# A change to a kernel

A Trainium2 kernel in Tile. Each change is traced through the code before it is run; then its result is given, and at the end why.

## The inputs

From the reference program:

~~~python
kernel_name = 'mk_seq_preln_d1_jaxref_r8_923712'
_drawn_inputs = setup_inputs
def setup_inputs(seed: int=0):
    np.random.seed(seed)
    _w = jnp.asarray
    def _L0_attn_setup():
        import jax, jax.numpy as jnp
        import numpy as np
        D_MODEL = 128
        D_STATE = 16
        D_CONV = 4
        EXPAND = 2
        D_INNER = EXPAND * D_MODEL
        DT_RANK = (D_MODEL + 15) // 16
        BATCH = 2
        SEQLEN = 256
        key = jax.random.key(seed)
        ks = jax.random.split(key, 8)
        s = lambda k, shape, scale: jax.random.normal(k, shape, dtype=jnp.float32) * scale
        return {'x': s(ks[0], (BATCH, SEQLEN, D_MODEL), 1.0), 'W_in': s(ks[1], (D_MODEL, 2 * D_INNER), D_MODEL ** (-0.5)), 'conv_w': s(ks[2], (D_INNER, 1, D_CONV), 0.3), 'conv_b': jnp.zeros((D_INNER,), dtype=jnp.float32), 'W_x': s(ks[3], (D_INNER, DT_RANK + 2 * D_STATE), D_INNER ** (-0.5)), 'W_dt': s(ks[4], (DT_RANK, D_INNER), 2.0 * DT_RANK ** (-0.5)), 'b_dt': s(ks[5], (D_INNER,), 0.1), 'A_log': jnp.log(jnp.tile(jnp.arange(1, D_STATE + 1, dtype=jnp.float32), (D_INNER, 1))), 'D': jnp.ones((D_INNER,), dtype=jnp.float32), 'W_out': s(ks[6], (D_INNER, D_MODEL), D_INNER ** (-0.5))}
    _L0_attn_in = _L0_attn_setup()
    def _L0_ffn_setup():
        import jax, jax.numpy as jnp
        import numpy as np
        B, T, C = (4, 256, 128)
        E, FF, TOPK = (8, 256, 2)
        key = jax.random.key(seed)
        k1, k2, k3, k4 = jax.random.split(key, 4)
        s_in = 1.0 / np.sqrt(C)
        s_ff = 1.0 / np.sqrt(FF)
        return {'x': jax.random.normal(k1, (B, T, C), dtype=jnp.float32), 'gate_w': jax.random.normal(k2, (E, C), dtype=jnp.float32) * s_in, 'w1': jax.random.normal(k3, (E, FF, C), dtype=jnp.float32) * s_in, 'w2': jax.random.normal(k4, (E, C, FF), dtype=jnp.float32) * s_ff}
    _L0_ffn_in = _L0_ffn_setup()
    _d = {'L0_attn_x': _L0_attn_in['x'], 'L0_attn_W_in': _L0_attn_in['W_in'], 'L0_attn_conv_w': _L0_attn_in['conv_w'], 'L0_attn_conv_b': _L0_attn_in['conv_b'], 'L0_attn_W_x': _L0_attn_in['W_x'], 'L0_attn_W_dt': _L0_attn_in['W_dt'], 'L0_attn_b_dt': _L0_attn_in['b_dt'], 'L0_attn_A_log': _L0_attn_in['A_log'], 'L0_attn_D': _L0_attn_in['D'], 'L0_attn_W_out': _L0_attn_in['W_out'], 'L0_ffn_gate_w': _L0_ffn_in['gate_w'], 'L0_ffn_w1': _L0_ffn_in['w1'], 'L0_ffn_w2': _L0_ffn_in['w2']}
    _x0 = _d['L0_attn_x']
    _d['L0_attn_x'] = jax.random.normal(jax.random.fold_in(jax.random.key(seed), 1), (32, 256, 128), dtype=_x0.dtype)
    del _x0
    return _d
def setup_inputs(seed=0):
    import zlib
    import numpy as np
    out = dict(_drawn_inputs(seed))
    spreads = {'L0_attn_conv_b': (0.0, 0.1), 'L0_attn_D': (1.0, 0.2)}
    factors = {'L0_attn_b_dt': 3.332}
    for name, (base, spread) in spreads.items():
        noise = np.random.default_rng([zlib.crc32(name.encode()), seed]).standard_normal(out[name].shape)
        drawn = base * np.exp(spread * noise) if base else spread * noise
        out[name] = jnp.asarray(drawn.astype(out[name].dtype))
    for name, factor in factors.items():
        out[name] = (out[name] * factor).astype(out[name].dtype)
    return out
~~~

## The kernel

This version passes the check below. Lines that stand in the diff are not repeated here, as marked.

~~~python
from contextlib import ExitStack
import concourse.bass as bass
import concourse.tile as tile
from concourse import mybir
# ... lines 5 to 10 stand in the diff
P = 128
BPT = 2
L = 256
TOK = BPT * L
Q = TOK // P
DI = 256
DC = DI // P
NS = 16
NP = NS // 2
RK = 8
KC = 4
PADL = 4
E = 8
FF = 256
# ... lines 25 to 38 stand in the diff
    tc: tile.TileContext,
    x: bass.AP,
    w_in: bass.AP,
    conv_w: bass.AP,
    conv_b: bass.AP,
    w_x: bass.AP,
    w_dt: bass.AP,
    b_dt: bass.AP,
    a_log: bass.AP,
    d_skip: bass.AP,
    w_out: bass.AP,
    gate_t: bass.AP,
    w1_t: bass.AP,
    w2_t: bass.AP,
    out: bass.AP,
):
    nc = tc.nc
    NT = x.shape[0] // TOK
    PSUM = bass.MemoryType.PSUM
    DRAM = bass.MemoryType.DRAM
    cp = ctx.enter_context(tc.tile_pool(name="const", bufs=1))
    pw = ctx.enter_context(tc.tile_pool(name="pw", bufs=2))
    ps_y = ctx.enter_context(tc.tile_pool(name="ps_y", bufs=1, space=PSUM))
    ps_u = ctx.enter_context(tc.tile_pool(name="ps_u", bufs=1, space=PSUM))
    ps_d = ctx.enter_context(tc.tile_pool(name="ps_d", bufs=1, space=PSUM))
    ps_w = ctx.enter_context(tc.tile_pool(name="ps_w", bufs=4, space=PSUM))
# ... lines 65 to 284 stand in the diff
            y = d["y"] = ps_y.tile([P, Q, P], F32, tag="y", name=f"y_{i}_{c}")
# ... lines 286 to 302 stand in the diff
                    start=False,
# ... lines 304 to 322 stand in the diff
                    po[:, q, :],
                    d["yt", c][:, q * P : (q + 1) * P],
                    wo_sb[:, c, :],
# ... lines 326 to 383 stand in the diff
                    pe[:, q, :],
                    hs[:, f, q * P : (q + 1) * P],
                    w2_sb[:, e, f, :],
# ... lines 387 to 394 stand in the diff
                )
            nc.gpsimd.tensor_tensor(x2, x2, sc, ALU.add)
        else:
            for q in range(Q):
# ... lines 399 to 479 stand in the diff
    L0_attn_conv_w,
    L0_attn_conv_b,
    L0_attn_W_x,
    L0_attn_W_dt,
    L0_attn_b_dt,
    L0_attn_A_log,
    L0_attn_D,
    L0_attn_W_out,
    L0_ffn_gate_w,
    L0_ffn_w1,
    L0_ffn_w2,
):
    import numpy as np
    import concourse.bacc as bacc
    from concourse.bass_utils import run_bass_kernel_spmd
    def per_channel(a):
        a = np.asarray(a)
        return np.moveaxis(a.reshape((DC, P) + a.shape[1:]), 0, 1)
    arrays = {
        "x": np.asarray(L0_attn_x).reshape(-1, P),
        "w_in": np.asarray(L0_attn_W_in),
        "conv_w": np.asarray(L0_attn_conv_w).reshape(DI, KC).T,
        "conv_b": per_channel(L0_attn_conv_b),
        "w_x": np.asarray(L0_attn_W_x),
        "w_dt": np.asarray(L0_attn_W_dt),
        "b_dt": np.asarray(L0_attn_b_dt).reshape(1, DI),
        "a_log": per_channel(L0_attn_A_log),
        "d_skip": per_channel(L0_attn_D),
        "w_out": np.asarray(L0_attn_W_out),
        "gate_t": np.asarray(L0_ffn_gate_w).T,
        "w1_t": np.transpose(np.asarray(L0_ffn_w1), (2, 0, 1)),
        "w2_t": np.transpose(np.asarray(L0_ffn_w2).reshape(E, P, FC, P), (3, 0, 2, 1)),
    }
    arrays = {f"in_{k}": np.ascontiguousarray(v) for k, v in arrays.items()}
    nc = bacc.Bacc("TRN2", target_bir_lowering=False, num_devices=1)
    args = [
        nc.dram_tensor(k, v.shape, mybir.dt.from_np(v.dtype), kind="ExternalInput").ap()
        for k, v in arrays.items()
    ]
    o = nc.dram_tensor("out", arrays["in_x"].shape, F32, kind="ExternalOutput").ap()
    with tile.TileContext(nc) as tc:
        mamba_moe_kernel(tc, *args, o)
    r = run_bass_kernel_spmd(nc, [arrays], core_ids=[0])
    return r.results[0]["out"].reshape(np.shape(L0_attn_x))
~~~

## The check

Each version is built for the chip and then run in the instruction-level simulator with its race detector on. The run must end, and the outputs must be finite and agree with the reference within bounds. A version can fail by a data race, a semaphore race, a deadlock, NaN or inf, wrong values, a read of memory that it has not written, or a refusal by the build. The simulator fills memory that was never written with NaN and refuses most reads of bytes that still belong to an earlier tile. Tile gives a tile its slot at its first write; tiles of one tag take their slots in the order in which the code first writes them, while other ready work may be reordered; a deadlock over slots is found when the kernel is built.

## Change 1, to the kernel above

~~~diff
--- before.py
+++ after.py
@@ -5,6 +5,7 @@
 from concourse.masks import make_identity
 from concourse._compat import with_exitstack
 F32 = mybir.dt.float32
+F32R = mybir.dt.float32r
 AF = mybir.ActivationFunctionType
 ALU = mybir.AluOpType
 AX = mybir.AxisListType
@@ -25,14 +26,23 @@
 FC = FF // P
 EPS = 1e-5
 STEPS = DC * NP
-BIG = 3.0e38
+DT0 = 2 * NS
+ONE = DT0 + RK
+HR = 64
+EXP_SET = "natural_log_exp_and_others"
 NDA = 9
 NB = 4
-NC_ = 5
-SILU_AT = 4
-EXP_AT = 10
-MOE_ACT = (1, 4, 6)
-NSMALL = 1.0e-38
+NC_ = 4
+NH = 3
+NHS = 8
+ON_ACT = (0, 1, 2, 7)
+T_YSUM, T_INPUT, T_SCAN = 0.0, 0.1, 0.55
+DECAYS_AT = {
+    0: -2.0, 1: -1.8, 2: -1.0, 3: -0.8, 4: 0.0, 5: 0.2, 6: 1.0, 7: 1.2, 8: 2.3,
+    9: 3.0, 10: 3.2, 11: 4.6, 12: 4.8, 13: 12.0, 14: 13.0, 15: 13.2,
+}
+IN_AT = (21.5, 22.5, 23.5, 24.3, 24.7, 25.3, 25.7, 26.5)
+OUT_AT = (26.7, 27.6, 28.6, 29.6, 30.6, 31.6, 32.6, 33.6)
 @with_exitstack
 def mamba_moe_kernel(
     ctx: ExitStack,
@@ -65,220 +75,273 @@
     dram = ctx.enter_context(tc.tile_pool(name="dram", bufs=2, space=DRAM))
     xq = x.rearrange("(n q p) d -> n p q d", q=Q, p=P)
     oq = out.rearrange("(n q p) d -> n p q d", q=Q, p=P)
-    def load_x(i, name):
-        t = pw.tile([P, Q, P], F32, tag="x", name=f"x_{name}{i}", bufs=3)
-        nc.sync.dma_start(out=t, in_=xq[i])
-        return t
-    x_first = load_x(0, "a")
-    w_in_sb = cp.tile([P, 2 * DI], F32, name="w_in_sb")
-    nc.sync.dma_start(out=w_in_sb, in_=w_in)
-    wc_sb = cp.tile([P, KC, DI], F32, name="wc_sb")
-    nc.sync.dma_start(out=wc_sb, in_=conv_w.unsqueeze(0).to_broadcast([P, KC, DI]))
-    DT0 = 2 * NS
-    NR = DT0 + RK + 1
-    wx_sb = cp.tile([P, DC, NR], F32, name="wx_sb")
-    nc.gpsimd.memset(wx_sb[:, :, NR - 1 :], 0.0)
-    wx_v = w_x.rearrange("(c p) n -> p c n", p=P)
-    nc.sync.dma_start(out=wx_sb[:, :, :DT0], in_=wx_v[:, :, RK:])
-    nc.sync.dma_start(out=wx_sb[:, :, DT0 : DT0 + RK], in_=wx_v[:, :, :RK])
+    ident = cp.tile([P, P], F32, name="ident")
+    cb_sb = cp.tile([P, DC], F32, name="cb_sb")
+    wx_sb = cp.tile([P, DC, HR], F32, name="wx_sb")
+    one_sb = cp.tile([P, 1], F32, name="one_sb")
     wdt_sb = cp.tile([P, DI], F32, name="wdt_sb")
-    nc.sync.dma_start(out=wdt_sb[DT0 : DT0 + RK, :], in_=w_dt)
-    nc.sync.dma_start(out=wdt_sb[DT0 + RK : NR, :], in_=b_dt)
-    cb_sb = cp.tile([P, DC], F32, name="cb_sb")
-    nc.scalar.dma_start(out=cb_sb, in_=conv_b)
-    dsk_sb = cp.tile([P, DC], F32, name="dsk_sb")
-    nc.scalar.dma_start(out=dsk_sb, in_=d_skip)
-    al_sb = cp.tile([P, DC, NS], F32, name="al_sb")
-    nc.scalar.dma_start(out=al_sb, in_=a_log)
+    a_sb = cp.tile([P, DC, NS], F32, name="a_sb")
+    dd_sb = cp.tile([P, DC, P], F32, name="dd_sb")
+    mhalf = cp.tile([P, Q], F32, name="mhalf")
+    before = cp.tile([P, E, E], F32, name="before")
     wo_sb = cp.tile([P, DC, P], F32, name="wo_sb")
-    nc.sync.dma_start(out=wo_sb, in_=w_out.rearrange("(c p) m -> p c m", p=P))
-    gt_sb = cp.tile([P, E], F32, name="gt_sb")
-    nc.sync.dma_start(out=gt_sb, in_=gate_t)
-    w1_sb = cp.tile([P, E, FF], F32, name="w1_sb")
-    nc.sync.dma_start(out=w1_sb, in_=w1_t)
     w2_sb = cp.tile([P, E, FC, P], F32, name="w2_sb")
-    nc.sync.dma_start(out=w2_sb, in_=w2_t)
-    ident = cp.tile([P, P], F32, name="ident")
-    make_identity(nc, ident)
-    mhalf = cp.tile([P, Q], F32, name="mhalf")
-    nc.gpsimd.memset(mhalf, -0.5)
-    before = cp.tile([P, E, E], F32, name="before")
-    nc.gpsimd.memset(before, 1.0)
-    nc.gpsimd.affine_select(
-        out=before,
-        in_=before,
-        compare_op=ALU.is_gt,
-        fill=0.0,
-        base=0,
-        pattern=[[1, E], [-1, E]],
-        channel_multiplier=0,
-    )
-    a_sb = cp.tile([P, DC, NS], F32, name="a_sb")
-    nc.scalar.activation(a_sb, al_sb, AF.Exp)
-    nc.vector.tensor_scalar_mul(a_sb, a_sb, -1.0)
-    nc.vector.tensor_mul(
-        wc_sb, wc_sb, w_in_sb[:, :DI].unsqueeze(1).to_broadcast([P, KC, DI])
-    )
-    dd_sb = cp.tile([P, DC, P], F32, name="dd_sb")
-    for c in range(DC):
-        nc.vector.tensor_scalar_mul(dd_sb[:, c, :], ident, dsk_sb[:, c : c + 1])
-    da_bufs = []
-    for k in range(NDA):
-        t = cp.tile([P, 2, BPT, L], F32, name=f"da_{k}", tag=f"da_{k}")
-        nc.gpsimd.memset(t[:, :, :, 0:1], 0.0)
-        da_bufs.append(t)
-    xt_bufs = []
-    for k in range(2):
-        t = cp.tile([P, BPT, PADL + L], F32, name=f"xt_{k}", tag=f"xt_{k}")
-        nc.gpsimd.memset(t[:, :, :PADL], 0.0)
-        xt_bufs.append(t)
+    wc_r = [cp.tile([P, KC, DI], F32R, name=f"wc_r{k}") for k in range(2)]
+    wr_r = [cp.tile([P, DI], F32R, name=f"wr_r{k}") for k in range(2)]
+    w1_r = [cp.tile([P, E, FF], F32R, name=f"w1_r{k}") for k in range(2)]
+    gt_r = [cp.tile([P, E], F32R, name=f"gt_r{k}") for k in range(2)]
+    xt1_r = [cp.tile([P, BPT, PADL + L], F32R, name=f"xt1_r{k}") for k in range(2)]
+    da_bufs = [cp.tile([P, 2, BPT, L], F32, name=f"da_{k}") for k in range(NDA)]
+    PARTS = ((0, 1), (1, 0), (0, 0))
+    def split(parts, src, eng=None):
+        (eng or nc.vector).tensor_copy(parts[0], src)
+        nc.vector.tensor_tensor(parts[1], src, parts[0].bitcast(F32), ALU.subtract)
     def flat(t):
         return t.rearrange("p a b -> p (a b)")
     def psw(name):
         return ps_w.tile([P, TOK], F32, tag="w", name=name)
-    def layernorm(src, name, eng):
-        st = pw.tile([P, Q, 6], F32, tag="st", name=f"st_{name}")
-        mv = pw.tile([P, Q, 2], F32, tag="mv", name=f"mv_{name}")
+    def big(name):
+        return pw.tile([P, DC, TOK], F32, tag="hs", name=name, bufs=NHS)
+    st = {}
+    todo = []
+    def at(time, piece):
+        todo.append((time, len(todo), piece))
+    def load_x(i, what):
+        t = pw.tile([P, Q, P], F32, tag="x", name=f"x{what}_{i}", bufs=2)
+        nc.sync.dma_start(out=t, in_=xq[i])
+        return t
+    def setup_first():
+        st[0] = {"x": load_x(0, "a")}
+        w_in_sb = big("w_in")[:, 0, :]
+        nc.sync.dma_start(out=w_in_sb, in_=w_in)
+        cwb = big("cwb").rearrange("p c (k d) -> p (c k) d", d=DI)
+        nc.scalar.dma_start(out=cwb, in_=conv_w.unsqueeze(0).to_broadcast([P, KC, DI]))
+        nc.scalar.dma_start(out=cb_sb, in_=conv_b)
+        nc.gpsimd.memset(wx_sb, 0.0)
+        wx_v = w_x.rearrange("(c p) n -> p c n", p=P)
+        nc.sync.dma_start(out=wx_sb[:, :, :DT0], in_=wx_v[:, :, RK:])
+        nc.sync.dma_start(out=wx_sb[:, :, DT0 : DT0 + RK], in_=wx_v[:, :, :RK])
+        for r in (DT0, HR + DT0):
+            nc.sync.dma_start(out=wdt_sb[r : r + RK, :], in_=w_dt)
+            nc.sync.dma_start(out=wdt_sb[r + RK : r + RK + 1, :], in_=b_dt)
+        al = pw.tile([P, DC, NS], F32, tag="sm0", name="al", bufs=1)
+        nc.scalar.dma_start(out=al, in_=a_log)
+        dsk = pw.tile([P, DC], F32, tag="sm1", name="dsk", bufs=1)
+        nc.scalar.dma_start(out=dsk, in_=d_skip)
+        nc.gpsimd.memset(mhalf, -0.5)
+        make_identity(nc, ident)
+        for t in xt1_r:
+            nc.gpsimd.memset(t.bitcast(F32)[:, :, :PADL], 0.0)
+        for t in da_bufs:
+            nc.gpsimd.memset(t[:, :, :, 0:1], 0.0)
+        nc.vector.tensor_mul(
+            cwb, cwb, w_in_sb[:, :DI].unsqueeze(1).to_broadcast([P, KC, DI])
+        )
+        split(wc_r, cwb)
+        split(wr_r, w_in_sb[:, DI:])
+        nc.vector.tensor_add(one_sb, ident[:, ONE : ONE + 1], ident[:, HR + ONE : HR + ONE + 1])
+        nc.scalar.preload_act_table_set(EXP_SET)
+        nc.scalar.activation(a_sb, al, AF.Exp)
+        nc.vector.tensor_scalar_mul(a_sb, a_sb, -1.0)
+        for c in range(DC):
+            nc.vector.tensor_scalar_mul(dd_sb[:, c, :], ident, dsk[:, c : c + 1])
+    def setup_rest():
+        nc.sync.dma_start(out=wo_sb, in_=w_out.rearrange("(c p) m -> p c m", p=P))
+        gt = pw.tile([P, E], F32, tag="sm0", name="gt", bufs=1)
+        nc.sync.dma_start(out=gt, in_=gate_t)
+        split(gt_r, gt)
+        for hf in range(2):
+            w1h = big(f"w1h{hf}").rearrange("p c (e f) -> p (c e) f", f=FF)
+            es = slice(hf * E // 2, (hf + 1) * E // 2)
+            nc.sync.dma_start(out=w1h, in_=w1_t[:, es, :])
+            split([t[:, es, :] for t in w1_r], w1h)
+        nc.sync.dma_start(out=w2_sb, in_=w2_t)
+        nc.gpsimd.memset(before, 1.0)
+        nc.gpsimd.affine_select(
+            out=before,
+            in_=before,
+            compare_op=ALU.is_gt,
+            fill=0.0,
+            base=0,
+            pattern=[[1, E], [-1, E]],
+            channel_multiplier=0,
+        )
+    def ln_stats(i, src, what):
+        d = st[i]
+        sta = pw.tile([P, Q, 6], F32, tag="st", name=f"st_{what}{i}")
+        mv = d["mv"] = pw.tile([P, Q, 2], F32, tag="mv", name=f"mv_{what}{i}")
         for q in range(Q):
-            nc.vector.bn_stats(st[:, q, :], src[:, q, :])
+            nc.vector.bn_stats(sta[:, q, :], src[:, q, :])
         for q in range(Q):
-            nc.vector.bn_aggr(mv[:, q, :], st[:, q, :])
-        rs = pw.tile([P, Q], F32, tag="rs", name=f"rs_{name}")
-        ve = pw.tile([P, Q], F32, tag="ve", name=f"ve_{name}")
+            nc.vector.bn_aggr(mv[:, q, :], sta[:, q, :])
+        ve = pw.tile([P, Q], F32, tag="ve", name=f"ve_{what}{i}")
         nc.vector.tensor_scalar_add(ve, mv[:, :, 1], EPS)
+        rs = d["rs"] = pw.tile([P, Q], F32, tag="rs", name=f"rs_{what}{i}")
         nc.gpsimd.tensor_tensor(rs, ve, mhalf, ALU.pow)
-        xn = pw.tile([P, Q, P], F32, tag="xn", name=f"xn_{name}", bufs=1)
+    def ln_apply(i, src, what):
+        d = st[i]
+        mr = pw.tile([P, Q], F32, tag="mr", name=f"mr_{what}{i}")
+        nc.vector.scalar_tensor_tensor(mr, d["mv"][:, :, 0], -1.0, d["rs"], ALU.mult, ALU.mult)
+        xn = d["xn"] = pw.tile([P, Q, P], F32, tag="xn", name=f"xn_{what}{i}", bufs=1)
         for q in range(Q):
-            eng.tensor_scalar(
-                xn[:, q, :], src[:, q, :], mv[:, q, 0:1], rs[:, q : q + 1], ALU.subtract, ALU.mult
+            nc.scalar.activation(
+                xn[:, q, :],
+                src[:, q, :],
+                AF.Identity,
+                bias=mr[:, q : q + 1],
+                scale=d["rs"][:, q : q + 1],
             )
-        return xn
     def transposes(dst, src):
         for q in range(Q):
             nc.tensor.transpose(dst[:, q * P : (q + 1) * P], src[:, q, :], ident)
-    st = {}
-    def stage_a(i):
-        d = st[i] = {}
-        xin = x_first if i == 0 else load_x(i, "a")
-        xn = layernorm(xin, f"a{i}", nc.gpsimd)
-        yield
+    def load_in(i):
+        st[i] = {"x": load_x(i, "a")}
+    def norm1(i):
+        ln_stats(i, st[i]["x"], "a")
+    def norm1_apply(i):
+        ln_apply(i, st[i]["x"], "a")
+    def norm1_t(i):
         pt = psw(f"pt_a{i}")
-        transposes(pt, xn)
-        xt = xt_bufs[i % 2]
-        nc.scalar.copy(xt[:, :, PADL:], pt.rearrange("p (s t) -> p s t", s=BPT))
-        yield
-        d["pc"] = []
-        for c in range(DC):
-            pc = psw(f"pc_{i}_{c}")
-            pcv = pc.rearrange("p (s t) -> p s t", s=BPT)
-            o = PADL - KC + 1
-            for k in range(KC):
+        transposes(pt, st[i]["xn"])
+        v = pt.rearrange("p (s t) -> p s t", s=BPT)
+        nc.scalar.copy(xt1_r[0][:, :, PADL:], v)
+        nc.vector.tensor_tensor(
+            xt1_r[1][:, :, PADL:], v, xt1_r[0].bitcast(F32)[:, :, PADL:], ALU.subtract
+        )
+    def conv(i, c):
+        pc = st[i]["pc", c] = psw(f"pc_{i}_{c}")
+        pcv = pc.rearrange("p (s t) -> p s t", s=BPT)
+        o = PADL - KC + 1
+        k = 0
+        for a, b in PARTS:
+            for j in range(KC):
                 nc.tensor.matmul(
                     pcv,
-                    wc_sb[:, k, c * P : (c + 1) * P],
-                    xt[:, :, o + k : o + k + L],
+                    wc_r[a][:, j, c * P : (c + 1) * P],
+                    xt1_r[b][:, :, o + j : o + j + L],
                     start=(k == 0),
-                    stop=(k == KC - 1),
-                )
-            d["pc"].append(pc)
-            yield
-        d["xt1"] = xt
-    def stage_silu(i):
-        d = st[i]
-        u = d["u"] = pw.tile([P, DC, TOK], F32, tag="u", name=f"u_{i}")
-        for c in range(DC):
-            nc.scalar.activation(u[:, c, :], d["pc"][c], AF.Silu, bias=cb_sb[:, c : c + 1])
-        yield
+                    stop=(k == 3 * KC - 1),
+                )
+                k += 1
+    def silu_u(i, c):
+        u = st[i]["u", c] = pw.tile([P, TOK], F32, tag="u", name=f"u_{i}_{c}", bufs=3)
+        nc.scalar.activation(u, st[i].pop(("pc", c)), AF.Silu, bias=cb_sb[:, c : c + 1])
+    def project(i):
+        d = st[i]
         pd = psw(f"pd_{i}")
         for c in range(DC):
-            nc.tensor.matmul(
-                pd[:NR, :], wx_sb[:, c, :], u[:, c, :], start=(c == 0), stop=(c == DC - 1)
+            for s in range(BPT):
+                nc.tensor.matmul(
+                    pd[s * HR : (s + 1) * HR, :L],
+                    wx_sb[:, c, :],
+                    d["u", c][:, s * L : (s + 1) * L],
+                    start=(c == 0),
+                    stop=(c == DC - 1),
+                    skip_group_check=True,
+                )
+        s_sb = d["s"] = pw.tile([P, L], F32, tag="s", name=f"s_{i}", bufs=1)
+        nc.scalar.activation(s_sb, pd[:, :L], AF.Identity, bias=one_sb)
+        bc = d["bc"] = dram.tile([DT0, TOK], F32, tag="bc", name=f"bc_{i}")
+        for s in range(BPT):
+            nc.sync.dma_start(
+                out=bc[:, s * L : (s + 1) * L], in_=s_sb[s * HR : s * HR + DT0, :]
             )
-        s_sb = d["s"] = pw.tile([NR, TOK], F32, tag="s", name=f"s_{i}", bufs=1)
-        nc.scalar.activation(s_sb, pd[:NR, :], AF.Identity, bias=ident[:NR, NR - 1 : NR])
-        bc = d["bc"] = dram.tile([DT0, TOK], F32, tag="bc", name=f"bc_{i}")
-        nc.sync.dma_start(out=bc, in_=s_sb[:DT0, :])
-        yield
-        g = d["g"] = pw.tile([P, Q, DI], F32, tag="g", name=f"g_{i}")
-        for s in range(BPT):
-            pg = psw(f"pg_{i}_{s}").rearrange("p (h d) -> p h d", h=L // P)
-            for hf in range(L // P):
+    def gates(i, s):
+        d = st[i]
+        if s == 0:
+            d["g"] = pw.tile([P, Q, DI], F32, tag="g", name=f"g_{i}")
+        pg = psw(f"pg_{i}_{s}").rearrange("p (h d) -> p h d", h=L // P)
+        for hf in range(L // P):
+            for k, (a, b) in enumerate(PARTS):
                 nc.tensor.matmul(
                     pg[:, hf, :],
-                    d["xt1"][:, s, PADL + hf * P : PADL + (hf + 1) * P],
-                    w_in_sb[:, DI:],
+                    xt1_r[a][:, s, PADL + hf * P : PADL + (hf + 1) * P],
+                    wr_r[b],
+                    start=(k == 0),
+                    stop=(k == 2),
+                )
+        nc.scalar.activation(d["g"][:, s * (L // P) : (s + 1) * (L // P), :], pg, AF.Silu)
+    def delta_z(i):
+        d = st[i]
+        z = d["z"] = [psw(f"pz_{i}_{c}") for c in range(DC)]
+        for k in range(DC):
+            for s in range(BPT):
+                c = (k + s) % DC
+                r = slice(s * HR + DT0, s * HR + ONE + 1)
+                nc.tensor.matmul(
+                    z[c][:, s * L : (s + 1) * L],
+                    wdt_sb[r, c * P : (c + 1) * P],
+                    d["s"][r, :],
                     start=True,
                     stop=True,
                 )
-            nc.scalar.activation(
-                g[:, s * (L // P) : (s + 1) * (L // P), :], pg, AF.Silu
-            )
-            yield
-    def stage_delta(i):
-        d = st[i]
-        z = []
-        t = pw.tile([P, DC, TOK], F32, tag="hs", name=f"t_{i}", bufs=5)
+        t = d["t"] = pw.tile([P, DC, TOK], F32, tag="t", name=f"t_{i}", bufs=1)
         for c in range(DC):
-            pz = psw(f"pz_{i}_{c}")
-            nc.tensor.matmul(
-                pz, wdt_sb[DT0:NR, c * P : (c + 1) * P], d["s"][DT0:NR, :], start=True, stop=True
-            )
-            nc.scalar.activation(t[:, c, :], pz, AF.Abs)
-            z.append(pz)
-        nc.scalar.activation(t, t, AF.Exp, scale=-1.0)
-        w = pw.tile([P, DC, TOK], F32, tag="hs", name=f"w_{i}", bufs=5)
-        nc.scalar.activation(w, t, AF.Identity, bias=1.0)
-        lw = pw.tile([P, DC, TOK], F32, tag="hs", name=f"lw_{i}", bufs=5)
-        nc.scalar.activation(lw, w, AF.Ln)
-        nc.vector.scalar_tensor_tensor(t, w, 1.0, t, ALU.subtract, ALU.subtract)
-        nc.vector.tensor_tensor(lw, lw, t, ALU.subtract)
+            nc.scalar.activation(t[:, c, :], z[c], AF.Abs)
+    def delta_exp(i):
+        d = st[i]
+        nc.scalar.preload_act_table_set(EXP_SET)
+        nc.scalar.activation(d["t"], d["t"], AF.Exp, scale=-1.0)
         de = d["de"] = pw.tile([P, DC, TOK], F32, tag="de", name=f"de_{i}")
-        for c in range(DC):
-            nc.vector.scalar_tensor_tensor(
-                de[:, c, :], z[c], 0.0, lw[:, c, :], ALU.max, ALU.add
-            )
+        nc.scalar.activation(de, d["t"], AF.Identity, bias=1.0)
+        nc.vector.scalar_tensor_tensor(d["t"], de, 1.0, d["t"], ALU.subtract, ALU.subtract)
+    def delta_ln(i):
+        de = st[i]["de"]
+        nc.scalar.activation(de, de, AF.Ln)
+        nc.vector.tensor_tensor(de, de, st[i]["t"], ALU.subtract)
+    def delta(i, c):
+        de = st[i]["de"]
+        nc.vector.scalar_tensor_tensor(
+            de[:, c, :], st[i]["z"][c], 0.0, de[:, c, :], ALU.max, ALU.add
+        )
     def pair(k):
         return k // NP, (k % NP if k < NP else STEPS - 1 - k)
+    def da_of(i, k):
+        return da_bufs[(i * STEPS + k) % NDA]
     def decays(i, k):
         c, p = pair(k)
-        da = da_bufs[(i * STEPS + k) % NDA]
         de = st[i]["de"][:, c, :].rearrange("p (s t) -> p s t", s=BPT)
         for m in range(2):
             n = 2 * p + m
             nc.scalar.activation(
-                da[:, m, :, 1:], de[:, :, 1:], AF.Exp, scale=a_sb[:, c, n : n + 1]
+                da_of(i, k)[:, m, :, 1:], de[:, :, 1:], AF.Exp, scale=a_sb[:, c, n : n + 1]
             )
     rows = {}
-    def load_rows(i, k):
+    def load_rows(i, k, what):
         _, p = pair(k)
-        for what, nb, back in (("b", NB, NB), ("c", NC_, NC_ - 1)):
-            if k >= NP and k < NP + back:
-                rows[what, i, k] = rows[what, i, STEPS - 1 - k]
-                continue
-            r = pw.tile([P, 2, TOK], F32, tag=f"r{what}", name=f"r{what}_{i}_{k}", bufs=nb)
-            o = (0 if what == "b" else NS) + 2 * p
-            nc.sync.dma_start(
-                out=r, in_=st[i]["bc"][o : o + 2, :].unsqueeze(0).to_broadcast([P, 2, TOK])
-            )
-            rows[what, i, k] = r
+        nb, o = (NB, 0) if what == "b" else (NC_, NS)
+        back = nb if what == "b" else nb - 1
+        if NP <= k < NP + back:
+            rows[what, i, k] = rows[what, i, STEPS - 1 - k]
+            return
+        r = pw.tile([P, 2, TOK], F32, tag=f"r{what}", name=f"r{what}_{i}_{k}", bufs=nb)
+        o += 2 * p
+        nc.sync.dma_start(
+            out=r, in_=st[i]["bc"][o : o + 2, :].unsqueeze(0).to_broadcast([P, 2, TOK])
+        )
+        rows[what, i, k] = r
+    def drive(i, c):
+        du = st[i]["du"] = ps_u.tile([P, TOK], F32, tag="du", name=f"du_{i}_{c}")
+        nc.vector.tensor_mul(du, st[i]["de"][:, c, :], st[i]["u", c])
+    def inputs(i, k):
+        d = st[i]
+        db = d["db"] = ps_d.tile([P, 2, TOK], F32, tag="db", name=f"db_{i}_{k}")
+        nc.vector.tensor_mul(
+            db, d["du"].unsqueeze(1).to_broadcast([P, 2, TOK]), rows["b", i, k]
+        )
     def scan(i, k):
         d = st[i]
-        c, p = pair(k)
-        if k % NP == 0:
-            du = d["du"] = ps_u.tile([P, TOK], F32, tag="du", name=f"du_{i}_{c}")
-            nc.vector.tensor_mul(du, d["de"][:, c, :], d["u"][:, c, :])
-        rb = rows[("b", i, k)]
-        rc = rows[("c", i, k)]
-        db = ps_d.tile([P, 2, TOK], F32, tag="db", name=f"db_{i}_{k}")
-        nc.vector.tensor_mul(db, d["du"].unsqueeze(1).to_broadcast([P, 2, TOK]), rb)
-        h = pw.tile([P, 2, TOK], F32, tag="h", name=f"h_{i}_{k}", bufs=4)
-        da = da_bufs[(i * STEPS + k) % NDA]
+        h = d["h", k] = pw.tile([P, 2, TOK], F32, tag="h", name=f"h_{i}_{k}", bufs=NH)
         nc.vector.tensor_tensor_scan(
-            flat(h), da.rearrange("p a b c -> p (a b c)"), flat(db), 0.0, ALU.mult, ALU.add
+            flat(h),
+            da_of(i, k).rearrange("p a b c -> p (a b c)"),
+            flat(d["db"]),
+            0.0,
+            ALU.mult,
+            ALU.add,
         )
-        nc.gpsimd.tensor_tensor(h, h, rc, ALU.mult)
-        return h
-    def ysum(i, k, h):
+        nc.gpsimd.tensor_tensor(h, h, rows["c", i, k], ALU.mult)
+    def ysum(i, k):
         d = st[i]
         c, p = pair(k)
         if k % NP == 0:
@@ -286,17 +349,17 @@
             for q in range(Q):
                 nc.tensor.matmul(
                     y[:, q, :],
-                    d["u"][:, c, q * P : (q + 1) * P],
+                    d["u", c][:, q * P : (q + 1) * P],
                     dd_sb[:, c, :],
                     start=(q == 0),
                     stop=False,
                     skip_group_check=True,
                 )
-        y = d["y"]
+        h = d.pop(("h", k))
         for m in range(2):
             for q in range(Q):
                 nc.tensor.matmul(
-                    y[:, q, :],
+                    d["y"][:, q, :],
                     h[:, m, q * P : (q + 1) * P],
                     ident,
                     is_transpose=True,
@@ -304,19 +367,20 @@
                     stop=(k % NP == NP - 1 and m == 1),
                     skip_group_check=True,
                 )
-    def gated(i, c):
-        d = st[i]
-        yz = pw.tile([P, Q, P], F32, tag="yz", name=f"yz_{i}_{c}", bufs=1)
+    def gate(i, c):
+        d = st[i]
+        yz = d["yz"] = pw.tile([P, Q, P], F32, tag="yz", name=f"yz_{i}_{c}", bufs=1)
         nc.vector.tensor_mul(yz, d["y"], d["g"][:, :, c * P : (c + 1) * P])
+    def gate_t_(i, c):
         pt = psw(f"pyt_{i}_{c}")
-        transposes(pt, yz)
-        yt = pw.tile([P, TOK], F32, tag=f"yt{c}", name=f"yt_{i}_{c}", bufs=1)
+        transposes(pt, st[i]["yz"])
+        yt = st[i]["yt", c] = pw.tile([P, TOK], F32, tag=f"yt{c}", name=f"yt_{i}_{c}", bufs=1)
         nc.scalar.copy(yt, pt)
-        d["yt", c] = yt
-    def stage_c(i):
-        d = st[i]
-        xin = load_x(i, "c")
-        po = psw(f"po_{i}").rearrange("p (q d) -> p q d", q=Q)
+    def load_res(i):
+        st[i]["x"] = load_x(i, "c")
+    def out_proj(i):
+        d = st[i]
+        po = d["po"] = psw(f"po_{i}").rearrange("p (q d) -> p q d", q=Q)
         for q in range(Q):
             for c in range(DC):
                 nc.tensor.matmul(
@@ -326,58 +390,88 @@
                     start=(c == 0),
                     stop=(c == DC - 1),
                 )
+    def norm2(i):
+        d = st[i]
         x2 = d["x2"] = pw.tile([P, Q, P], F32, tag="x2", name=f"x2_{i}", bufs=2)
-        nc.vector.tensor_add(x2, xin, po)
-        xn = layernorm(x2, f"c{i}", nc.gpsimd)
-        yield
+        nc.vector.tensor_add(x2, d["x"], d["po"])
+        ln_stats(i, x2, "c")
+    def norm2_apply(i):
+        ln_apply(i, st[i]["x2"], "c")
+    def norm2_t(i):
+        d = st[i]
         pt = psw(f"pt_c{i}")
-        transposes(pt, xn)
-        xt = d["xt"] = pw.tile([P, TOK], F32, tag="xt", name=f"xt_c{i}", bufs=1)
-        nc.scalar.copy(xt, pt)
-        yield
+        transposes(pt, d["xn"])
+        xt = d["xt"] = [
+            pw.tile([P, TOK], F32R, tag=f"xt{k}", name=f"xt{k}_{i}", bufs=1) for k in range(2)
+        ]
+        nc.scalar.copy(xt[0], pt)
+        nc.vector.tensor_tensor(xt[1], pt, xt[0].bitcast(F32), ALU.subtract)
+    def router_scores(i):
+        d = st[i]
         psc = psw(f"psc_{i}")[:, : Q * E].rearrange("p (q e) -> p q e", q=Q)
         for q in range(Q):
-            nc.tensor.matmul(
-                psc[:, q, :], xt[:, q * P : (q + 1) * P], gt_sb, start=True, stop=True
-            )
-        s = pw.tile([P, Q, E], F32, tag="sc", name=f"sc_{i}")
+            for k, (a, b) in enumerate(PARTS):
+                nc.tensor.matmul(
+                    psc[:, q, :],
+                    d["xt"][a][:, q * P : (q + 1) * P],
+                    gt_r[b],
+                    start=(k == 0),
+                    stop=(k == 2),
+                )
+        s = d["sc"] = pw.tile([P, Q, E], F32, tag="sc", name=f"sc_{i}")
         nc.vector.tensor_copy(s, psc)
+    def router_rank(i, part):
+        d = st[i]
+        s = d["sc"]
         s_j = s.unsqueeze(2).to_broadcast([P, Q, E, E])
         s_e = s.unsqueeze(3).to_broadcast([P, Q, E, E])
-        gtr = pw.tile([P, Q, E, E], F32, tag="gtr", name=f"gtr_{i}", bufs=1)
-        nc.vector.tensor_tensor(gtr, s_j, s_e, ALU.is_gt)
-        eq = pw.tile([P, Q, E, E], F32, tag="eq", name=f"eq_{i}", bufs=1)
-        nc.vector.tensor_tensor(eq, s_j, s_e, ALU.is_equal)
-        nc.vector.tensor_mul(eq, eq, before.unsqueeze(1).to_broadcast([P, Q, E, E]))
-        nc.vector.tensor_add(gtr, gtr, eq)
-        rank = pw.tile([P, Q, E], F32, tag="rank", name=f"rank_{i}")
-        nc.vector.tensor_reduce(rank, gtr, AX.X, ALU.add)
-        mx = pw.tile([P, Q], F32, tag="mx", name=f"mx_{i}")
-        nc.vector.tensor_reduce(mx, s, AX.X, ALU.max)
-        ex = pw.tile([P, Q, E], F32, tag="ex", name=f"ex_{i}")
-        nc.vector.tensor_sub(ex, s, mx.unsqueeze(2).to_broadcast([P, Q, E]))
-        nc.scalar.activation(ex, ex, AF.Exp)
+        if part == 0:
+            eq = d["eq"] = pw.tile([P, Q, E, E], F32, tag="eq", name=f"eq_{i}", bufs=1)
+            nc.vector.tensor_tensor(eq, s_j, s_e, ALU.is_equal)
+        elif part == 1:
+            eq = d["eq"]
+            nc.vector.tensor_mul(eq, eq, before.unsqueeze(1).to_broadcast([P, Q, E, E]))
+        elif part == 2:
+            gtr = d["gtr"] = pw.tile([P, Q, E, E], F32, tag="gtr", name=f"gtr_{i}", bufs=1)
+            nc.vector.tensor_tensor(gtr, s_j, s_e, ALU.is_gt)
+        elif part == 3:
+            nc.vector.tensor_add(d["gtr"], d["gtr"], d["eq"])
+        elif part == 4:
+            rank = d["rank"] = pw.tile([P, Q, E], F32, tag="rank", name=f"rank_{i}")
+            nc.vector.tensor_reduce(rank, d["gtr"], AX.X, ALU.add)
+        else:
+            mx = pw.tile([P, Q], F32, tag="mx", name=f"mx_{i}")
+            nc.vector.tensor_reduce(mx, s, AX.X, ALU.max)
+            ex = d["ex"] = pw.tile([P, Q, E], F32, tag="ex", name=f"ex_{i}")
+            nc.vector.tensor_sub(ex, s, mx.unsqueeze(2).to_broadcast([P, Q, E]))
+    def router_exp(i):
+        nc.scalar.activation(st[i]["ex"], st[i]["ex"], AF.Exp)
+    def router_weights(i):
+        d = st[i]
         cw = d["cw"] = pw.tile([P, Q, E], F32, tag="cw", name=f"cw_{i}")
-        nc.vector.scalar_tensor_tensor(cw, rank, 2.0, ex, ALU.is_lt, ALU.mult)
+        nc.vector.scalar_tensor_tensor(cw, d["rank"], 2.0, d["ex"], ALU.is_lt, ALU.mult)
         sm = pw.tile([P, Q], F32, tag="sm", name=f"sm_{i}")
         nc.vector.tensor_reduce(sm, cw, AX.X, ALU.add)
         nc.vector.reciprocal(sm, sm)
         nc.vector.tensor_mul(cw, cw, sm.unsqueeze(2).to_broadcast([P, Q, E]))
-        yield
     def moe_in(i, e):
         d = st[i]
-        hs = d["hs", e] = pw.tile([P, FC, TOK], F32, tag="hs", name=f"hs_{i}_{e}", bufs=5)
+        hs = d["hs", e] = big(f"hs_{i}_{e}")
         for f in range(FC):
             pf = psw(f"pf_{i}_{e}_{f}")
-            nc.tensor.matmul(
-                pf, w1_sb[:, e, f * P : (f + 1) * P], d["xt"], start=True, stop=True
-            )
+            for k, (a, b) in enumerate(PARTS):
+                nc.tensor.matmul(
+                    pf,
+                    w1_r[a][:, e, f * P : (f + 1) * P],
+                    d["xt"][b],
+                    start=(k == 0),
+                    stop=(k == 2),
+                )
             nc.scalar.activation(hs[:, f, :], pf, AF.Silu)
     def moe_out(i, e):
         d = st[i]
-        hs = d["hs", e]
-        x2, cw = d["x2"], d["cw"]
-        pe = psw(f"pe_{i}_{e}").rearrange("p (q d) -> p q d", q=Q)
+        hs = d.pop(("hs", e))
+        pe = d["pe", e] = psw(f"pe_{i}_{e}").rearrange("p (q d) -> p q d", q=Q)
         for q in range(Q):
             for f in range(FC):
                 nc.tensor.matmul(
@@ -387,8 +481,12 @@
                     start=(f == 0),
                     stop=(f == FC - 1),
                 )
-        if e in MOE_ACT:
-            sc = pw.tile([P, Q, P], F32, tag="sc_o", name=f"sco_{i}_{e}", bufs=1)
+    def moe_add(i, e):
+        d = st[i]
+        x2, cw = d["x2"], d["cw"]
+        pe = d.pop(("pe", e))
+        if e in ON_ACT:
+            sc = pw.tile([P, Q, P], F32, tag="sco", name=f"sco_{i}_{e}", bufs=1)
             for q in range(Q):
                 nc.scalar.activation(
                     sc[:, q, :], pe[:, q, :], AF.Copy, scale=cw[:, q, e : e + 1]
@@ -399,81 +497,63 @@
                 nc.vector.scalar_tensor_tensor(
                     x2[:, q, :], pe[:, q, :], cw[:, q, e : e + 1], x2[:, q, :], ALU.mult, ALU.add
                 )
-    def stage_moe(i):
-        for e in range(E):
-            moe_in(i, e)
-            if e >= 2:
-                moe_out(i, e - 2)
-            yield
-        for e in (E - 2, E - 1):
-            moe_out(i, e)
-            yield
+    def store(i):
         nc.sync.dma_start(out=oq[i], in_=st[i]["x2"])
         del st[i]
-    def run(g):
-        for _ in g:
-            pass
-    total = NT * STEPS
-    made = [0]
-    def make_decays(upto):
-        while made[0] < min(upto, total):
-            decays(made[0] // STEPS, made[0] % STEPS)
-            made[0] += 1
-    loaded = [0]
-    def make_rows(upto):
-        while loaded[0] < min(upto, total) and "bc" in st.get(loaded[0] // STEPS, {}):
-            load_rows(loaded[0] // STEPS, loaded[0] % STEPS)
-            loaded[0] += 1
-    with tc.manual_schedule(engines={mybir.EngineType.Activation}):
-        run(stage_a(0))
-        run(stage_silu(0))
-        make_rows(NB)
-        stage_delta(0)
-        pend = []
-        for i in range(NT):
-            c_gen = stage_c(i - 1) if i > 0 else iter(())
-            a_gen = stage_a(i + 1) if i + 1 < NT else iter(())
-            silu = None
-            for k in range(STEPS):
-                gk = i * STEPS + k
-                if k < SILU_AT:
-                    make_decays(i * STEPS + SILU_AT - 1 + 2 + 2 * k)
-                elif k >= EXP_AT:
-                    if k == EXP_AT and i + 1 < NT:
-                        stage_delta(i + 1)
-                    make_decays(gk + 3 + (k - EXP_AT) // 2)
-                make_rows(gk + NB)
-                h = scan(i, k)
-                pend.append((i, k, h))
-                if len(pend) > 1:
-                    ysum(*pend.pop(0))
-                    pi, pk, _ = (i, k - 1, None) if k > 0 else (i - 1, STEPS - 1, None)
-                    if pk % NP == NP - 1:
-                        gated(pi, pk // NP)
-                        if pk == STEPS - 1:
-                            next(c_gen, None)
-                if 0 < k < SILU_AT:
-                    next(c_gen, None)
-                    next(a_gen, None)
-                    if k >= 2:
-                        next(a_gen, None)
-                if k == SILU_AT:
-                    run(c_gen)
-                    run(a_gen)
-                    sg = stage_silu(i + 1) if i + 1 < NT else iter(())
-                    mg = stage_moe(i - 1) if i > 0 else iter(())
-                    next(sg, None)
-                if SILU_AT <= k < EXP_AT:
-                    next(mg, None)
-                    next(sg, None)
-                    next(mg, None)
-                elif k >= EXP_AT:
-                    next(mg, None)
-        while pend:
-            ysum(*pend.pop(0))
-        gated(NT - 1, DC - 1)
-        run(stage_c(NT - 1))
-        run(stage_moe(NT - 1))
+    at(-100, setup_first)
+    at(-9.0, setup_rest)
+    for i in range(NT):
+        o = i * STEPS
+        def on(time, fn, *args, o=o, i=i):
+            at(o + time, lambda: fn(i, *args))
+        if i > 0:
+            on(-26.0, load_in)
+        on(-23.3, norm1)
+        on(-21.6, norm1_apply)
+        on(-15.4, norm1_t)
+        on(-12.9, conv, 0)
+        on(-11.9, conv, 1)
+        on(-11.0, silu_u, 0)
+        on(-10.9, silu_u, 1)
+        on(-10.6, project)
+        on(-8.6, gates, 0)
+        on(-8.4, gates, 1)
+        on(-5.9, delta_z)
+        on(-5.0, delta_exp)
+        on(-4.2, delta_ln)
+        on(-3.6, delta, 0)
+        on(-3.3, delta, 1)
+        for k in range(STEPS):
+            on(DECAYS_AT[k], decays, k)
+            on(max(k - NB, -4) + 0.6 if k < NP else k - NB + 0.6, load_rows, k, "b")
+            on(max(k - NC_, -4) + 1.6 if k < NP else k - NC_ + 1.6, load_rows, k, "c")
+            if k % NP == 0:
+                on(k + T_INPUT - 0.05, drive, k // NP)
+            on(k + T_INPUT, inputs, k)
+            on(k + T_SCAN, scan, k)
+            on(k + 2 + T_YSUM, ysum, k)
+        for c in range(DC):
+            e = (c + 1) * NP
+            on(e + 1.2, gate, c)
+            on(e + 1.8, gate_t_, c)
+        on(14.0, load_res)
+        on(18.4, out_proj)
+        on(19.2, norm2)
+        on(20.3, norm2_apply)
+        on(21.0, norm2_t)
+        on(21.6, router_scores)
+        for k in range(6):
+            on(22.2 + 0.4 * k, router_rank, k)
+        on(27.9, router_exp)
+        on(27.95, router_weights)
+        for e in range(E):
+            on(IN_AT[e], moe_in, e)
+            on(OUT_AT[e], moe_out, e)
+            on(max(OUT_AT[e] + 0.7, 28.0), moe_add, e)
+        on(35.0, store)
+    with tc.manual_schedule():
+        for _, _, piece in sorted(todo, key=lambda v: v[:2]):
+            piece()
 def kernel(
     L0_attn_x,
     L0_attn_W_in,
~~~

### Trace

1. Hunks in diff order.
- `F32R` and the module-level constants `DT0=32`, `ONE=40`, `HR=64`, `NH=3`, `NHS=8` and time tables added; `NC_` goes from 5 to 4.
- Const pool: `w_in_sb`, `wc_sb`, `w1_sb`, `gt_sb`, `xt_bufs` give way to float32r pairs `wc_r`, `wr_r`, `w1_r`, `gt_r`, `xt1_r` (one buffer pair for all tiles); `wx_sb` widens to 64 columns; `one_sb` is new; staging goes through tag `hs`.
- Layernorm splits into `ln_stats` and `ln_apply` (ScalarE, tags `mr`, `xn`).
- `conv`, `gates`, `router_scores`, `moe_in`: three float32r matmuls per product.
- `project`: two partition halves of one bank `pd`; `delta_z`: two row tiles into `z[0]`, `z[1]`.
- Softplus in tags `t`, `de`; scan split into `drive`, `inputs`, `scan`; tags `u` (3), `h` (3), `x` (2).
- Generators give way to a time-sorted list under `tc.manual_schedule()` for all engines.

2. SBUF per partition, in bytes. Const: ident 512, wx 512, wdt 1024, a 128, dd 1024, before 256, wo 1024, w2 8192, `wc_r` 8192, `wr_r` 2048, `w1_r` 16384, `gt_r` 64, `xt1_r` 2×2080=4160, `da` 9×4096=36864, cb, one and mhalf 96 padded: 80480.
Pool `pw`: hs 32768, x 4096, xn 2048, u 6144, s 1024, g 8192, t 4096, de 8192, rb 16384, rc 16384, h 12288, yz 2048, yt 4096, x2 4096, xt 4096, eq and gtr 2048, sco 2048: 130048. Small tags: sm0 128, sm1 32, st 192, mv 64, ve, rs, mr 192, sc, rank, ex, cw 1024, mx, sm 128: 1760.
Total 212288. The Trainium skill, "SBUF — State Buffer", gives about 208 KiB usable, leaving about 500 bytes. It fits at 32-byte padding. PSUM: y 1, du 1, db 2, w 4 = 8 banks, unchanged.

3. Tag `w`, four slots. In the frame of tile i, next-tile pieces sit at +16, previous-tile pieces at −16.
- pt_a(i+1) 0.6, read at once. pyt(i−1,1) 1.8 likewise. po(i−1) 2.4, read by `norm2` at 3.2.
- pc0 3.1 and pc1 4.1 are held until `silu_u` at 5.0 and 5.1. At 5.0 `norm2_t(i−1)` (21.0−16) sorts before `silu_u(i+1,0)`, being appended earlier: pc0, pc1, pt_c = 3 live.
- pd 5.4, pf pairs 5.5 to 10.5, psc 5.6, pg 7.4 and 7.6, pyt 9.8: each has its reader in the same piece.
- z0, z1 at 10.1 are held until `delta` at 12.4 and 12.7. `moe_in(7)` at 10.5 takes two more, freed by its own Silu.
- pe0 10.7 is read at max(27.4, 28.0)−16 = 12.0; pe1 11.6 is read at 12.3. From 11.6: z0, z1, pe0, pe1 = 4 live. The next request is pe2 at 12.6, after three releases.
The count touches 4 and never exceeds it; no request waits on a later reader.

4. SBUF tags.
- `x` (2): xa(i+2) 6.0 to 10.4, xc(i) 14.0 to 19.2; xa(i+3) comes at 22. At most two.
- `u` (3): u(i,0) lives −11 to 2.0 (`ysum` k=0), u(i,1) until 10.0. u(i+1,0) at 5.0 and u(i+1,1) at 5.1 make three with u(i,1).
- `h` (3): h(k) is written at k+0.55 and read at k+2.0; two live at each write.
- `hs` (8): eight written 21.5 to 26.5, first read 26.7, last 33.6, next written 37.5. Setup uses four, all read in setup.
- `xn` (1): norm2 20.3 to 21.0; norm1 of i+3 at 26.4 to 32.6; next norm2 36.3. `mv`, `rs`, `mr` alternate the same way.
- `xt` (1): read until 26.5, rewritten 37.0. `x2` (2): 19.2 to 35.0. `de` (2): −5 to 13.2. `g` (2): −8.6 to 17.2. `yt0` 9.8 to 18.4. `sm0`: `al` is read before `gt` is loaded.
- `rb` (4): b0..b3 load at −3.4..−0.4; b4..b7 at 0.6..3.6 follow `inputs` at 0.1..3.1. k=8..11 reuse 7..4 (8.1..11.1). b12 loads at 8.6 into b7's slot, b15 at 11.6; the next tile's b0 at 12.6 follows the read at 12.1.
- `rc` (4): c0..c3 at −2.4..0.6; c4 at 1.6 has c0, c1 free. c5, c6, c7 serve k=10, 9, 8. c11 at 8.6, c15 at 12.6; next c0 at 13.6 joins c14, c15. Within four.
- `y` (1): gate(0) at 9.2 precedes `ysum(8)` at 10.0; gate(1) at 17.2 precedes 18.0. `du`, `db` are consumed before each rewrite.

5. Single buffers. `xt1_r` is written at −15.4 and last read at −8.4; the next write is at 0.6. `da`: decay k overwrites global slot k−9. decay 0 at −2.0 (14.0 earlier frame) follows scan 7; decay 7 at 1.2 follows the previous scan 14 at −1.45; decay 8 at 2.3 follows scan 15 at −0.45; decays 9, 10, 11, 12 at 3.0, 3.2, 4.6, 4.8 follow scans 0..3 at 0.55, 1.55, 2.55, 3.55. decays 13, 14, 15 at 12.0, 13.0, 13.2 precede scans at 13.55, 14.55, 15.55. `de` is final at −3.3, before −2.0.

6. First writes. `setup_rest` at −9.0 writes `wo_sb`, `gt_r`, `w1_r`, `w2_sb`, `before`; first readers are at 18.4 or later. `wx_sb` is fully memset, so `pd[:, :L]` is written on all 128 partitions and `s_sb` is whole. `one_sb` adds identity columns 40 and 104, giving the ones row that meets `b_dt` at rows 40 and 104. `wdt_sb` is read only at 32:41 and 96:105, both loaded.

7. `project` accumulation: do two open groups in one bank clear each other? Order: (c0,s0) start on partitions 0–63, (c0,s1) start on 64–127, then both add. The Trainium skill, "PSUM — Partial Sum Buffer", states that a first matmul clears bits only on the quadrants it writes, so the halves are independent. In `gates` and `router_scores` each group finishes before the next start, which clears bits and leaves data.

8. `delta_z`: that page warns that two TensorE writes from different row tiles into one bank collide. Issue order: z0[:, :256] from row 32, z1[:, 256:] from row 96, z1[:, :256] from row 32, z0[:, 256:] from row 96. The second and third are neighbours, write the same bank `z[1]` on all 128 partitions, and come from row tiles 32 and 96. `c = (k + s) % DC` separates the first pair and the second pair, but not the middle pair. Is anything between them? Their columns are disjoint, so no data dependency exists, and Tile gives two TensorE instructions queue order only. Program-order start does not stop row tiles from overlapping. No printed line puts a semaphore between them: this is a PSUM bank conflict on tile 0, at −5.9.

9. Float32r. `split` writes the rounded part, subtracts through `.bitcast(F32)`, and `PARTS` sums hi·lo, lo·hi, hi·hi, dropping only lo·lo. The padding memset goes through a `bitcast(F32)` view, not a float32r write; the Trainium skill does not say whether that is refused. `ln_apply` forms x·rs − mean·rs; softplus keeps its terms, with `de` in place of `w` and `lw`. Router order matches the old code.

10. Weighing. Space fits by about 500 bytes, slots close at their limits, indices and values hold. A refusal over float32r operands or padding is possible but not shown by the printed lines. The one fault that the lines show is the unordered pair of row-tile writes into `z[1]`, met on every tile before any output is stored. The forecast is a PSUM bank conflict.

Verdict before the run: it fails with a data race (chance of passing: 42 in 100).

### Result

The version failed with a data race.

~~~text
PsumBankConflict: PSUM bank conflict (core 0): PE WRITE(pz_0_1_270) and the earlier PE WRITE(pz_0_1_270) both use PSUM bank 6, partitions 0-31, and nothing orders them: the earlier instruction is PE instruction #46 and engine PE is only synchronized with PE instructions through #32. PSUM collision: two Tensor Engine matmuls from different row tiles (stationary operands at SBUF partitions 96 and 32, tiling mode 32x128) write the same PSUM bank quadrant (partitions 0-127 and 0-127) without ordering. The PE array runs different row tiles of one tiling mode concurrently; on trn2 this is NRT error 1004 (PSUM_COLLISION) at 4 or more fp32 columns per matmul and silently wrong sums at 1-2 columns.
Prior Instruction I-272 :  PE Matmult wait:S[DMAHW2_49]>=32 out=[dt.float32@pz_0_1_270_set+256:[[512, 128], [1, 256]]] in=[dt.float32@s_0_215_set+24576:[[256, 9], [1, 256]], dt.float32@wdt_sb_79_set+24704:[[256, 9], [1, 128]]] start_tensor_calc=True stop_tensor_calc=True tile_size=(32, 128) tile_position=(96, 0) 
Current Instruction I-273 :  PE Matmult out=[dt.float32@pz_0_1_270_set:[[512, 128], [1, 256]]] in=[dt.float32@s_0_215_set+8192:[[256, 9], [1, 256]], dt.float32@wdt_sb_79_set+8320:[[256, 9], [1, 128]]] start_tensor_calc=True stop_tensor_calc=True tile_size=(32, 128) tile_position=(32, 0) 
~~~

## Trying a fix

Step 8 of the trace found this fault. I-272 (row 96, `z[1][:, 256:]`) and I-273 (row 32, `z[1][:, :256]`) are its middle pair, here `pz_0_1_270` in bank 6. Indexing tiles by `s` instead of `c` gives each bank one row tile.

~~~diff
--- before.py
+++ after.py
@@ -264,5 +264,7 @@
     def delta_z(i):
         d = st[i]
-        z = d["z"] = [psw(f"pz_{i}_{c}") for c in range(DC)]
+        z = d["z"] = [
+            psw(f"pz_{i}_{s}").rearrange("p (c t) -> p c t", c=DC) for s in range(BPT)
+        ]
         for k in range(DC):
             for s in range(BPT):
@@ -270,5 +272,5 @@
                 r = slice(s * HR + DT0, s * HR + ONE + 1)
                 nc.tensor.matmul(
-                    z[c][:, s * L : (s + 1) * L],
+                    z[s][:, c, :],
                     wdt_sb[r, c * P : (c + 1) * P],
                     d["s"][r, :],
@@ -277,6 +279,6 @@
                 )
         t = d["t"] = pw.tile([P, DC, TOK], F32, tag="t", name=f"t_{i}", bufs=1)
-        for c in range(DC):
-            nc.scalar.activation(t[:, c, :], z[c], AF.Abs)
+        for s in range(BPT):
+            nc.scalar.activation(t[:, :, s * L : (s + 1) * L], z[s], AF.Abs)
     def delta_exp(i):
         d = st[i]
@@ -290,9 +292,7 @@
         nc.scalar.activation(de, de, AF.Ln)
         nc.vector.tensor_tensor(de, de, st[i]["t"], ALU.subtract)
-    def delta(i, c):
-        de = st[i]["de"]
-        nc.vector.scalar_tensor_tensor(
-            de[:, c, :], st[i]["z"][c], 0.0, de[:, c, :], ALU.max, ALU.add
-        )
+    def delta(i, s):
+        de = st[i]["de"][:, :, s * L : (s + 1) * L]
+        nc.vector.scalar_tensor_tensor(de, st[i]["z"][s], 0.0, de, ALU.max, ALU.add)
     def pair(k):
         return k // NP, (k % NP if k < NP else STEPS - 1 - k)
~~~

Row 32 now writes only `z[0]` and row 96 only `z[1]`, so no bank meets two row tiles. `t` and `de` keep their layout, since each reader takes one sequence half of both channels. Both `delta` pieces finish at -3.3, before `decays` at -2.0 and `drive` at 0.05. Slots, space and release times stay the same. The remaining risk is a fault later than PE instruction 46, such as float32r values in the expert or router products, which the stopped run never reached. Chance of passing: 85 in 100.

The patched version passed the check.

The run confirms the cure in the simulator; the patched version was not run on a chip. It adds no wait and keeps all four matmuls. It gives up the split of `Abs` and `delta` by channel chunk: `drive` for chunk 0 now needs both `delta` pieces, which the time table places before it anyway. Another place to mend is the order in `delta_z`, with a wait between writes from different row tiles, at the cost of their overlap.

## Why change 1 failed

The deciding rule is in the Trainium skill, "PSUM — Partial Sum Buffer": different row tiles may not write one bank × quadrant at once, and software must order them. Before the change `wdt_sb[DT0:NR, ...]` used a single row tile, so queue order was enough. A chip would be expected to raise the error too: that page reports error 1004 at 4 or more fp32 columns per matmul, and these write 256.

The trace in hindsight. Step 8 decided it, before the run. It judged neighbours only: z[0] is also written from rows 32 and 96, by the first and fourth matmul, and no printed line waits on the first of them. The patched version removes that pair too.

Step 10's "one fault" leaves out the z[0] pair. Its "on every tile before any output is stored" is too wide: the store of tile 0 at 35.0 comes before `delta_z` of tile 3 at 42.1, so the pair is met before that tile's own store.

Step 9's "Router order matches the old code" holds for the arithmetic of the ranks, not for the order of the instructions: the old code computes `gtr` before `eq`, the new one `eq` and its product with `before` first. The ranks are the same.

The build accepted the version, which settles step 2's tight SBUF sum and the refusal doubt of steps 9 and 10. The patched version keeps `split`, `PARTS`, the padding memset, `project` and the time tables, so those hold in the simulator.

To carry over. When a change places matmul operands at different start partitions, so that they run as different row tiles, list for each PSUM tile which row tiles write it. Writes from two row tiles of one tiling mode into one bank × quadrant can collide even on disjoint columns unless something beyond queue order orders them, such as a wait; one PSUM tile per row tile avoids it.
